# A change to a kernel

A Trainium2 kernel in raw Bass. Each change is traced through the code before it is run; then its result is given, and at the end why.

## The inputs

The reference program's inputs, by name, type and shape:

~~~text
x: float32 [2, 256, 64, 64]
L0_conv_gn_weight: float32 [256]
L0_conv_gn_bias: float32 [256]
L0_conv_qkv_weight: float32 [768, 256]
L0_conv_qkv_bias: float32 [768]
L0_conv_proj_weight: float32 [256, 256]
L0_conv_proj_bias: float32 [256]
L1_conv_gamma0: float32 [256]
L1_conv_beta0: float32 [256]
L1_conv_w0: float32 [256, 256, 3, 3]
L1_conv_gamma1: float32 [256]
L1_conv_beta1: float32 [256]
L1_conv_w1: float32 [256, 256, 3, 3]
~~~

## The kernel

This version passes the check below. Parts that the changes do not touch are left out, as marked.

~~~python
from contextlib import ExitStack
import numpy as np
import concourse.bass as bass
from concourse import mybir
ALU = mybir.AluOpType
ACT = mybir.ActivationFunctionType
F32 = mybir.dt.float32
F16 = mybir.dt.float16
AX = mybir.AxisListType
RMAX = bass.bass_isa.ReduceOp.max
P = 128
B, C, H, W = 2, 256, 64, 64
CB = C // P
HEADS = 4
HD = C // HEADS
GROUPS = 32
N = H * W
TB = 512
NB = N // TB
KT = N // P
QT = TB // P
UNITS = 2 * QT * NB
PBUF = 4
TAPS = 9
PW = W + 2
CR = 2 * TB // W
CT = CR * W
BLOCKS = H // CR
EPS = 1e-5
GN_EPS = BN_EPS = EPS
SHIFT = 32768.0
RANGE = 4096.0
GN_MAX = float(np.sqrt(C // GROUPS * N))
BN_MAX = float(np.sqrt(B * N))
GW, GB, QKVB, PB, BN0, BN1 = 0, 2, 4, 10, 12, 16
NPAR = 20
IDENT, GAVG, MASK = 0, P, 2 * P
NCONST = 2 * P + TB
POOL_TILES = {False: [kt for kt in range(KT) if kt % 4 != 3], True: [0, 1] + list(range(6, KT - 4, 3))}
DVE_TILES = {last: [kt for kt in range(KT) if kt not in POOL_TILES[last]] for last in (False, True)}
DVE_ADDS = {last: len(DVE_TILES[last]) for last in (False, True)}
POOL_ADDS = {last: len(POOL_TILES[last]) - 1 for last in (False, True)}
SPLITS = 4
THREE = [kt for kt in range(15) if kt % 4 in (1, 2)]
def units_of(kt):
    first = 2 * kt + sum(t < kt for t in THREE)
    if kt in THREE:
        return [first], [first + 1], [first + 2]
    return ([first], [], [first + 1]) if first < UNITS else ([], [], [])
PER_BATCH = 2 * (NB - 2) + NB
NORM_PARTS = {kt: n for n, kt in enumerate((15, 17, 18, 19, 21, 22, 23, 25))}
NP = len(NORM_PARTS)
def adds_until(kt, last):
    if kt in DVE_TILES[last]:
        return DVE_TILES[last].index(kt) + 1
    return max(POOL_TILES[last].index(kt), 1)
def adds_before(adds, pair, qb):
    return pair * ((NB - 1) * adds[False] + adds[True]) + qb * adds[False]
class Shared:
    pass
def build(nc, x, qkv_t, proj_t, w0_t, w1_t, par_d, const_d, out):
    x1_d = nc.dram_tensor("x1_scratch", (B, CB, P, N), F32, kind="Internal").ap()
    with ExitStack() as top:
        def sem(name):
            return top.enter_context(nc.semaphore(name))
        def sb(stack, name, shape, dt=F32):
            return stack.enter_context(nc.sbuf_tensor(name, shape, dt))
        ps = top.enter_context(nc.psum_tensor("ps", [P, 8, TB], F32))
# ... lines 69 to 80 left out
        gn_a = sb(top, "gn_a", [P, B * CB])
        gn_b = sb(top, "gn_b", [P, B * CB])
# ... lines 83 to 88 left out
        xt = sb(top, "xt", [P, 2, CB, TB])
        x_used = sem("x_used")
        x_in = [sem("x_in0"), sem("x_in1")]
        y_out = [sem("y_out0"), sem("y_out1")]
        pv_done = sem("pv_done")
        proj_ready = sem("proj_ready")
# ... lines 95 to 100 left out
        g.proj_w, g.ones, g.gn_a, g.gn_b, g.bound, g.fscale = proj_w, ones, gn_a, gn_b, bound, fscale
        g.exp_scale, g.qk_bias, g.proj_bias, g.bn_st, g.xt = exp_scale, qk_bias, proj_bias, bn_st, xt
        g.x_used, g.x_in, g.pv_done, g.proj_ready = x_used, x_in, pv_done, proj_ready
# ... lines 104 to 110 left out
            g.xn = sb(first, "xn", [P, 2, CB, TB])
# ... lines 112 to 115 left out
def sign_weights(nc, act, g, signs, layer, c):
    act.wait_ge(g.wf_in, 16 * (c + (layer * CB + 1)))
    nc.scalar.activation(signs[:, bass.ds(c, 1)].rearrange("p c t o -> p (c t o)"), g.wf[:],
                         ACT.Sign).then_inc(g.sign_done, 1)
    act.wait_ge(g.sign_done, c + (layer * CB + 1))
    nc.scalar.activation(g.wf[:], g.wf[:], ACT.Abs,
                         accum_out=g.wsum[:, layer, bass.ds(c, 1)]).then_inc(g.wsum_ready, 1)
def prologue(nc, x, qkv_t, proj_t, w0_t, par_d, const_d, g):
    par, const, ones = g.par, g.const, g.ones
    with ExitStack() as ctx:
        def sem(name):
            return ctx.enter_context(nc.semaphore(name))
        def sb(name, shape, dt=F32):
            return ctx.enter_context(nc.sbuf_tensor(name, shape, dt))
# ... lines 130 to 155 left out
        def _(sp):
            for i in range(B * CB):
                sp.dma_start(xf[:, i, :], x[i // CB, i % CB]).then_inc(xf_in[i], 16)
            for s in range(2):
                sp.dma_start(g.xn[:, s], x[0, :, :, s * TB:(s + 1) * TB].rearrange("c p n -> p c n")).then_inc(
                    g.xn_in[s], 16)
            sp.dma_start(g.wst[:].rearrange("p c j o -> p (c j o)"), qkv_t[0]).then_inc(g.w_staged, 16)
            sp.dma_start(g.wf[:], w0_t[0]).then_inc(g.wf_in, 16)
        @block.scalar
        def _(act):
            act.dma_start(wq[:].rearrange("p h c j o -> p h (c j o)"),
                          qkv_t.rearrange("h p n -> p h n")).then_inc(wq_in, 16)
            act.dma_start(par[:], par_d).then_inc(par_in, 16)
            act.dma_start(g.proj_w[:], proj_t.rearrange("c p o -> p c o")).then_inc(proj_in, 16)
            act.dma_start(const[:], const_d).then_inc(const_in, 16)
            act.wait_ge(wq_in, 16)
            nc.scalar.activation(wq_abs[:], wq[:], ACT.Abs).then_inc(wq_abs_ready, 1)
            act.wait_ge(var_ready, 1)
            nc.scalar.activation(std[:], var[:], ACT.Sqrt).then_inc(std_ready, 1)
# ... lines 175 to 189 left out
        def _(pe):
# ... lines 191 to 206 left out
            mm(g.ps[:, 1, 0:2 * B * CB], const[:, GAVG:GAVG + P], mv[:].rearrange("p a b -> p (a b)"),
               start=True, stop=True).then_inc(gmean_mm, 1)
            pe.wait_ge(dev_ready, 1)
            mm(g.ps[:, 2, 0:B * CB], const[:, GAVG:GAVG + P], dev[:], start=True, stop=True).then_inc(gdev_mm, 1)
            pe.sem_inc(g.pv_done, 1)
            pe.sem_inc(g.proj_ready, 4)
        @block.vector
        def _(dve):
            steps = [0]
            def step(ins):
                steps[0] += 1
                ins.then_inc(small, 1)
                dve.wait_ge(small, steps[0])
# ... lines 220 to 222 left out
            v.scalar_tensor_tensor(out=xnb[:], in0=apar[:, GW:GW + 2], scalar=GN_MAX, in1=apar[:, GB:GB + 2],
                                   op0=ALU.mult, op1=ALU.add).then_inc(xnb_ready, 1)
            bn = apar[:, BN0:BN0 + 8].rearrange("p (l k c) -> p l k c", l=2, k=2)
            step(v.scalar_tensor_tensor(out=cbound[:], in0=bn[:, :, 0, :], scalar=BN_MAX, in1=bn[:, :, 1, :],
                                        op0=ALU.mult, op1=ALU.add))
            def stats(i):
                dve.wait_ge(xf_in[i], 16)
                for n in range(NB):
                    last = v.bn_stats(gn_st[:, i, n, :], xf[:, i, n * TB:(n + 1) * TB])
                step(last)
                return v.bn_aggr(mv[:, i, :], gn_st[:, i].rearrange("p n s -> p (n s)"))
# ... lines 234 to 239 left out
            step(v.tensor_reduce(loc[:, 0:2], qkb[:].rearrange("p (j h) -> p j h", j=2), AX.X, ALU.max))
            v.tensor_reduce(loc[:, 2:4], cbound[:], AX.X, ALU.max).then_inc(loc_ready, 1)
            dve.wait_ge(gmean_mm, 1)
            step(v.tensor_copy(mvg[:].rearrange("p a b -> p (a b)"), g.ps[:, 1, 0:2 * B * CB]))
            step(v.tensor_tensor(tmp[:], mv[:, :, 0], mvg[:, :, 0], ALU.subtract))
            v.tensor_tensor(dev[:], tmp[:], tmp[:], ALU.mult).then_inc(dev_ready, 1)
            dve.wait_ge(bound_ready, 1)
            step(v.tensor_scalar(g.bound[:], g.bound[:], 1e-6, None, ALU.max))
# ... lines 248 to 254 left out
            v.scalar_tensor_tensor(out=var[:], in0=g.ps[:, 2, 0:B * CB], scalar=GN_EPS, in1=mvg[:, :, 1],
                                   op0=ALU.add, op1=ALU.add).then_inc(var_ready, 1)
            dve.wait_ge(std_ready, 1)
            step(v.reciprocal(var[:], std[:]))
# ... lines 259 to 264 left out
def attention(nc, x, qkv_t, w0_t, x1_d, g):
    xt, y32, wst, x1t = g.xt, g.y32, g.wst, g.y_tile
    k2, q2, own, other, xn = g.k2, g.q2, g.own, g.other, g.xn
    ident = g.const[:, IDENT:IDENT + P]
    mask = g.const[0:QT, MASK:MASK + TB].rearrange("p (a n) -> p a n", a=QT)
    with ExitStack() as ctx:
        def sem(name):
            return ctx.enter_context(nc.semaphore(name))
        def sb(name, shape, dt=F32):
            return ctx.enter_context(nc.sbuf_tensor(name, shape, dt))
# ... lines 275 to 282 left out
        rec = sb("rec", [P, TB])
        o_all = sb("o_all", [P, CB, N])
        pair_bias = sb("pair_bias", [P, 2])
        pair_gn = sb("pair_gn", [P, 2, CB])
        m_part = sb("m_part", [P, UNITS])
        m_max = sb("m_max", [P, 2 * QT])
        m_neg = sb("m_neg", [P, 2 * QT])
        ps_v = [g.ps_o, g.ps_misc]
        xn_ready = sem("xn_ready")
        y_ready = sem("y_ready")
        hi_ready = sem("hi_ready")
        split_done = sem("split_done")
        qlo_done = sem("qlo_done")
        v_copied = sem("v_copied")
        s_ready = sem("s_ready")
        exp_done = sem("exp_done")
        dve_add, pool_add = sem("dve_add"), sem("pool_add")
        tot_ready = sem("tot_ready")
        sum_ready = sem("sum_ready")
# ... lines 302 to 314 left out
        def cols(i, n=TB):
            return bass.ds(i * n, n)
        @block.sync
        def _(sp):
            def load(src, b, n, s, used):
                sp.wait_ge(g.x_used, used)
                sp.dma_start(xt[:, s], src[b, :, :, cols(n)].rearrange("c p n -> p c n")).then_inc(g.x_in[s], 16)
            def store(b, n, s):
                sp.wait_ge(x1_ready, (b * NB + n + 3) * CB)
                sp.dma_start(x1_d[b, :, :, cols(n)].rearrange("c p n -> p c n"), x1t[:, s]).then_inc(g.y_out[s], 16)
            for b in range(B):
                before = b * PER_BATCH
                for hp in range(2):
# ... lines 328 to 331 left out
                    if pair < B * 2 - 1:
                        sp.wait_ge(g.proj_ready, 4 + (pair + 1) * (3 * NB))
                        sp.dma_start(wst[:].rearrange("p c j o -> p (c j o)"),
                                     qkv_t[1 - hp]).then_inc(g.w_staged, 16)
# ... lines 336 to 345 left out
                if b < B - 1:
                    sp.wait_ge(g.wsum_ready, b + 1)
                    sp.dma_start(g.wf[:], w0_t[b + 1]).then_inc(g.wf_in, 16)
                for s in range(2):
                    store(b, NB - 2 + s, s)
        @block.gpsimd
        def _(pool):
            def split(b, hp, n2, s):
                pn = (b * 2 + hp) * NB + n2 * 2 + s
                pool.wait_ge(g.pv_done, 1 + (b * 2 + hp) * (NB * KT))
                pool.wait_ge(hi_ready, pn * 2 + 1)
                for h in range(2):
                    nc.gpsimd.tensor_tensor(q2[h][own[h], cols(n2 * 2 + s)], y32[own[h], s, 0],
                                            q1[h][own[h], cols(n2 * 2 + s)], ALU.subtract).then_inc(qlo_done, 1)
            def sums(pair, qb, first, last):
                it = pair * NB + qb
                tiles, base = POOL_TILES[last], adds_before(POOL_ADDS, pair, qb)
                for n in range(1, POOL_ADDS[last] + 1):
                    pool.wait_ge(exp_done, it * KT + (tiles[n] + 1))
                    if n > 1:
                        pool.wait_ge(pool_add, base + (n - 1))
                    elif first:
                        pool.wait_ge(sum_ready, it + 1)
                    else:
                        pool.wait_ge(tot_ready, pair * (NB - 1) + qb + 1)
                    a = prob[:, tiles[0] % PBUF] if n == 1 else acc_pool[:]
                    nc.gpsimd.tensor_tensor(acc_pool[:], a, prob[:, tiles[n] % PBUF], ALU.add).then_inc(pool_add, 1)
                if not last:
                    pool.wait_ge(pool_add, base + POOL_ADDS[last])
                    pool.wait_ge(dve_add, adds_before(DVE_ADDS, pair, qb) + DVE_ADDS[last])
                    nc.gpsimd.tensor_tensor(tot[:], acc_pool[:], acc_dve[:], ALU.add).then_inc(tot_ready, 1)
            pool.sem_inc(tot_ready, 1)
            pool.sem_inc(sum_ready, 1)
            pool.sem_inc(qlo_done, 4)
            with pool.Fori(0, B) as b:
                with pool.Fori(0, 2) as hp:
                    with pool.Fori(0, NB // 2) as n2:
                        for s in range(2):
                            split(b, hp, n2, s)
                    pair = b * 2 + hp
                    sums(pair, 0, True, False)
                    with pool.Fori(1, NB - 1) as qb:
                        sums(pair, qb, False, False)
                    sums(pair, NB - 1, False, True)
        @block.scalar
        def _(act):
            def project(b, hp, n2, s):
                pn = (b * 2 + hp) * NB + n2 * 2 + s
                for j, dst in enumerate((q1, k1)):
                    act.wait_ge(g.proj_ready, 4 + pn * 3 + j + 1)
                    if j:
                        act.wait_ge(split_done, SPLITS * (pn + 1))
                    else:
                        act.wait_ge(qlo_done, 2 + 2 * pn)
                    nc.scalar.activation(y32[:, s, j], g.ps_s[:, s, j], ACT.Identity,
                                         bias=pair_bias[:, j:j + 1],
                                         scale=g.fscale[:, j:j + 1]).then_inc(y_ready, 1)
                    act.wait_ge(y_ready, 4 + pn * 2 + (j + 1))
                    for h in range(2):
                        last = nc.scalar.activation(dst[h][own[h], cols(n2 * 2 + s)], y32[own[h], s, j], ACT.Copy)
                    if j:
                        for h in range(2):
                            last = nc.scalar.activation(k2[h][own[h], cols(n2 * 2 + s)], y32[own[h], s, j], ACT.Copy)
                    last.then_inc(hi_ready, 1)
            def softmax(pair, qb, first, last=False):
                it = pair * NB + qb
                for kt in range(KT):
# ... lines 413 to 422 left out
                if not first:
                    act.wait_ge(norm_done, it * NP)
                nc.scalar.activation(o_raw[:], g.ps_o, ACT.Copy).then_inc(o_copied, 1)
            act.sem_inc(split_done, 2 * SPLITS)
            act.sem_inc(y_ready, 4)
            with act.Fori(0, B) as b:
                with act.Fori(0, 2) as hp:
# ... lines 430 to 436 left out
                    for s in range(2):
                        act.wait_ge(g.xn_in[s], 16 * (b * 2 + hp + 1))
                        for c in range(CB):
                            nc.scalar.activation(xn[:, s, c], xn[:, s, c], ACT.Identity, bias=pair_gn[:, 1, c:c + 1],
                                                 scale=pair_gn[:, 0, c:c + 1]).then_inc(xn_ready, 1)
                    act.wait_ge(g.pv_done, 1 + it0 * KT)
                    with act.Fori(0, NB // 2) as n2:
# ... lines 444 to 451 left out
        def _(pe):
            mm = nc.tensor.matmul
            def project(b, hp, n2, s, maxima):
                it0 = (b * 2 + hp) * NB
                pn = it0 + n2 * 2 + s
                pe.wait_ge(g.w_staged, 16 * (b * 2 + hp + 1))
                pe.wait_ge(xn_ready, (pn + 1) * CB)
                pe.wait_ge(y_ready, 2 + pn * 2)
                if not maxima:
                    pe.wait_ge(x1_ready, (b * NB + 1 + s) * CB)
                for j in range(2):
                    for c in range(CB):
                        last = mm(g.ps_s[:, s, j], wst[:, c, j, :], xn[:, s, c, :], start=(c == 0), stop=(c == CB - 1))
                    last.then_inc(g.proj_ready, 1)
                    if maxima:
                        first_maxima(it0, n2 - 1, s, [2 * j, 2 * j + 1])
                pe.wait_ge(v_copied, 1 + pn)
                if not maxima:
                    pe.wait_ge(norm_done if s else o_copied, it0 * NP if s else it0)
                for t in range(QT):
                    for c in range(CB):
                        last = mm(ps_v[s][:, t * P:(t + 1) * P], xn[:, s, c, t * P:(t + 1) * P], wst[:, c, 2, :],
                                  start=(c == 0), stop=(c == CB - 1))
                    if maxima and t == 1:
                        first_maxima(it0, n2 - 1, s, [4, 5])
                last.then_inc(g.proj_ready, 1)
                if maxima:
                    first_maxima(it0, n2 - 1, s, [6, 7])
            def first_maxima(it, n2, s, units):
                if units[0] == 0:
                    pe.wait_ge(split_done, SPLITS * (it + n2 * 2 + s + 3))
                for n in units:
                    h, t = n // QT, n % QT
                    pe.wait_ge(mx_used, 1 + it * UNITS + (n2 * 2 + s) * (2 * QT) + n)
                    mm(g.ps_max[:, n % 2], q1[h][:, t * P:(t + 1) * P], k1[h][:, cols(n2 * 2 + s)],
                       start=True, stop=True).then_inc(mx_ready, 1)
            def next_maxima(it, qb, units):
                for u in units:
                    h, t, kb = u // (QT * NB), u // NB % QT, u % NB
                    pe.wait_ge(mx_used, 1 + it * UNITS + u)
                    mm(g.ps_max[:, u % 2], q1[h][:, bass.ds(qb * TB + t * P, P)], k1[h][:, kb * TB:(kb + 1) * TB],
                       start=True, stop=True).then_inc(mx_ready, 1)
            def max_rows(it):
                pe.wait_ge(m_neg_ready, it + 1)
                for h in range(2):
                    last = mm(g.ps_misc[0:QT, h * P:(h + 1) * P], m_neg[:, h * QT:(h + 1) * QT], ident,
                              start=True, stop=True)
                last.then_inc(m_rows, 1)
            def column_sums(pair, qb, last):
                if last:
                    pe.wait_ge(pool_add, adds_before(POOL_ADDS, pair, qb) + POOL_ADDS[True])
                    pe.wait_ge(dve_add, adds_before(DVE_ADDS, pair, qb) + DVE_ADDS[True])
                else:
                    pe.wait_ge(tot_ready, pair * (NB - 1) + qb + 2)
                parts = [acc_pool, acc_dve] if last else [tot]
                for part in parts:
                    for h in range(2):
                        ins = mm(g.ps_misc[own[h], :], g.ones[:, 0:HD], part[:, h * TB:(h + 1) * TB],
                                 start=(part is parts[0]), stop=(part is parts[-1]))
                ins.then_inc(sum_ready, 1)
            def values(it, kt, first):
                pe.wait_ge(exp_done, it * KT + (kt + 1))
                if kt == 0 and not first:
                    pe.wait_ge(o_copied, it)
                for h in range(2):
                    last = mm(g.ps_o[own[h], :], vals[:, kt, own[h]], prob[:, kt % PBUF, h * TB:(h + 1) * TB],
                              start=(kt == 0), stop=(kt == KT - 1))
                last.then_inc(g.pv_done, 1)
# ... lines 520 to 544 left out
            def output_projection(b, n2, s, later):
                pe.wait_ge(norm_done, b * (2 * NB * NP) + (2 * NB - later) * NP)
                pe.wait_ge(x1_ready, (b * NB + n2 * 2 + s + 1) * CB)
                for m in range(CB):
                    for c in range(CB):
                        last = mm(g.ps_s[:, s, m], g.proj_w[:, c, m * P:(m + 1) * P],
                                  o_all[:, c, cols(n2 * 2 + s)], start=(c == 0), stop=(c == CB - 1))
                last.then_inc(out_ready, 1)
            with pe.Fori(0, B) as b:
                with pe.Fori(0, 2) as hp:
# ... lines 555 to 561 left out
                    for s in range(2):
                        first_maxima(it0, NB // 2 - 1, s, range(2 * QT))
                    pe.wait_ge(qlo_done, 4 + 2 * (it0 + NB))
                    pe.wait_ge(v_copied, 2 + it0 + NB)
                    max_rows(it0)
# ... lines 567 to 577 left out
        @block.vector
        def _(dve):
            v = nc.vector
            dve.sem_inc(v_copied, 2)
            dve.sem_inc(mx_used, 2)
            dve.sem_inc(x1_ready, 2 * CB)
            dve.sem_inc(x1_used, 2 * CB)
            for s in range(2):
                dve.sem_inc(g.y_out[s], 16)
            def project(b, hp, n2, s):
                pn = (b * 2 + hp) * NB + n2 * 2 + s
                dve.wait_ge(g.x_in[s], b * (8 * PER_BATCH) + hp * (8 * (NB - 2)) + n2 * 16)
                dve.wait_ge(g.proj_ready, 1 + pn * 3)
                for c in range(CB):
                    i = bass.ds(b * CB + c, 1)
                    v.tensor_scalar(xn[:, s, c], xt[:, s, c], g.gn_a[:, i], g.gn_b[:, i],
                                    ALU.mult, ALU.add).then_inc(xn_ready, 1)
                dve.wait_ge(xn_ready, (pn + 1) * CB)
                dve.sem_inc(g.x_used, 1)
            def split_q(b, hp, n2, s):
                pn = (b * 2 + hp) * NB + n2 * 2 + s
                here = cols(n2 * 2 + s)
                dve.wait_ge(g.pv_done, 1 + (b * 2 + hp) * (NB * KT))
                dve.wait_ge(hi_ready, pn * 2 + 1)
                for h in range(2):
                    v.tensor_copy(q1[h][other[h], here], q1[h][own[h], here]).then_inc(split_done, 1)
            def split_k(b, hp, n2, s):
                pn = (b * 2 + hp) * NB + n2 * 2 + s
                here = cols(n2 * 2 + s)
                dve.wait_ge(hi_ready, pn * 2 + 2)
                for h in range(2):
                    v.tensor_tensor(k1[h][other[h], here], y32[own[h], s, 1], k1[h][own[h], here],
                                    ALU.subtract).then_inc(split_done, 1)
            def copy_v(b, hp, n2, s):
                pn = (b * 2 + hp) * NB + n2 * 2 + s
                dve.wait_ge(g.proj_ready, 4 + (pn + 1) * 3)
                v.tensor_copy(vals[:, bass.ds((n2 * 2 + s) * QT, QT), :],
                              ps_v[s].rearrange("p (t d) -> p t d", t=QT)).then_inc(v_copied, 1)
            def first_maxima(it, n2, s, units):
                for n in units:
                    dve.wait_ge(mx_ready, it * UNITS + (n2 * 2 + s) * (2 * QT) + (n + 1))
                    v.tensor_reduce(m_part[:, bass.ds(n2 * 2 + (n * NB + s), 1)], g.ps_max[:, n % 2], AX.X,
                                    ALU.max).then_inc(mx_used, 1)
            def project_step(b, hp, n2, s, last=False):
                it0 = (b * 2 + hp) * NB
                before, after = (n2 - 1 + s, 1 - s), (n2 + s, 1 - s)
                if not last:
                    project(b, hp, *after)
                first_maxima(it0, n2 - 1, s, [0, 1])
                split_q(b, hp, *before)
                first_maxima(it0, n2 - 1, s, [2, 3])
                split_k(b, hp, *before)
                first_maxima(it0, n2 - 1, s, [4, 5])
                copy_v(b, hp, *before)
                first_maxima(it0, n2 - 1, s, [6, 7])
            def next_maxima(it, units):
                for u in units:
                    dve.wait_ge(mx_ready, it * UNITS + (u + 1))
                    v.tensor_reduce(m_part[:, u:u + 1], g.ps_max[:, u % 2], AX.X, ALU.max).then_inc(mx_used, 1)
            def negate_max(it):
                dve.wait_ge(mx_used, 2 + it * UNITS + UNITS)
                v.tensor_reduce(m_max[:], m_part[:].rearrange("p (t k) -> p t k", k=NB), AX.X,
                                ALU.max).then_inc(m_max_done, 1)
                dve.wait_ge(m_max_done, it + 1)
                v.tensor_scalar(m_neg[:], m_max[:], -1.0 / SHIFT, None, ALU.mult).then_inc(m_neg_ready, 1)
            def write_max_rows(it, qb):
                dve.wait_ge(m_rows, it + 1)
                for h in range(2):
                    s0 = other[h].start
                    v.tensor_tensor(q2[h][s0:s0 + QT, cols(qb)].rearrange("p (a n) -> p a n", a=QT),
                                    g.ps_misc[0:QT, h * P:(h + 1) * P].unsqueeze(1).to_broadcast([QT, QT, P]),
                                    mask, ALU.mult).then_inc(q2_ready, 1)
            def normalize(it, hp, qb, part, parts):
                size = TB // parts
                c = slice(part * size, (part + 1) * size)
                if part == 0:
                    dve.wait_ge(sum_ready, it + 2)
                    dve.wait_ge(o_copied, it + 1)
                v.reciprocal(rec[:, c], g.ps_misc[:, c]).then_inc(rec_done, NP // parts)
                dve.wait_ge(rec_done, it * NP + (part + 1) * (NP // parts))
                v.tensor_tensor(o_all[:, bass.ds(hp, 1), bass.ds(qb * TB + part * size, size)].rearrange(
                    "p a n -> p (a n)"), o_raw[:, c], rec[:, c], ALU.mult).then_inc(norm_done, NP // parts)
            def query_block(it, pair, hp, qb, first, with_max):
                adds, tiles, base = 0, DVE_TILES[not with_max], adds_before(DVE_ADDS, pair, qb)
                for kt in range(KT + 1):
# ... lines 663 to 665 left out
                    if kt - 1 in tiles:
                        dve.wait_ge(exp_done, it * KT + kt)
                        tile = prob[:, (kt - 1) % PBUF]
                        if adds:
                            dve.wait_ge(dve_add, base + adds)
                            v.tensor_tensor(acc_dve[:], acc_dve[:], tile, ALU.add).then_inc(dve_add, 1)
                        else:
                            dve.wait_ge(sum_ready if first else tot_ready,
                                        it + 1 if first else pair * (NB - 1) + qb + 1)
                            v.tensor_copy(acc_dve[:], tile).then_inc(dve_add, 1)
# ... lines 676 to 682 left out
            def residual(b, n2, s):
                nn = b * NB + n2 * 2 + s
                dve.wait_ge(out_ready, nn + 1)
                dve.wait_ge(g.x_in[s], b * (8 * PER_BATCH) + 16 * (NB - 2) + (n2 + 1) * 16)
                dve.wait_ge(g.y_out[s], 16 * (b * (NB // 2) + n2 + 1))
                dve.wait_ge(x1_used, (nn + 1) * CB)
                for m in range(CB):
                    v.scalar_tensor_tensor(out=x1t[:, s, m], in0=g.ps_s[:, s, m],
                                           scalar=g.proj_bias[:, m:m + 1], in1=xt[:, s, m],
                                           op0=ALU.add, op1=ALU.add).then_inc(x1_ready, 1)
                dve.wait_ge(x1_ready, (nn + 3) * CB)
                dve.sem_inc(g.x_used, 1)
            def statistics(b, n2, s):
                nn = b * NB + n2 * 2 + s
                for m in range(CB):
                    v.bn_stats(g.bn_st[:, m, bass.ds(nn, 1), :].rearrange("p a s -> p (a s)"),
                               x1t[:, s, m]).then_inc(x1_used, 1)
            with dve.Fori(0, B) as b:
                with dve.Fori(0, 2) as hp:
                    pair = b * 2 + hp
                    it0 = pair * NB
                    split_q(b, hp, 0, 0)
                    split_k(b, hp, 0, 0)
                    copy_v(b, hp, 0, 0)
                    dve.wait_ge(xn_ready, (it0 + 2) * CB)
                    project(b, hp, 1, 0)
                    with dve.Fori(1, NB // 2 - 1) as n2:
                        for s in range(2):
                            project_step(b, hp, n2, s)
                    project_step(b, hp, NB // 2 - 1, 0)
                    project_step(b, hp, NB // 2 - 1, 1, True)
                    split_q(b, hp, NB // 2 - 1, 1)
                    split_k(b, hp, NB // 2 - 1, 1)
                    copy_v(b, hp, NB // 2 - 1, 1)
                    for s in range(2):
                        first_maxima(it0, NB // 2 - 1, s, range(2 * QT))
                    negate_max(it0)
                    write_max_rows(it0, 0)
                    query_block(it0, pair, hp, 0, True, True)
                    with dve.Fori(1, NB - 1) as qb:
# ... lines 723 to 734 left out
def convolutions(nc, x1_d, w1_t, out, g):
    with ExitStack() as ctx:
        def sem(name):
            return ctx.enter_context(nc.semaphore(name))
        def sb(name, shape, dt=F32):
            return ctx.enter_context(nc.sbuf_tensor(name, shape, dt))
        rows = sb("rows", [P, 2, CB, CR + 2, W])
        comb = sb("comb", [P, CB, 4, CR // 2, W])
        parts = sb("parts", [P, 2, CB, 2, 4, CR // 2, PW], F16)
# ... lines 744 to 755 left out
        bn_a = sb("bn_a", [P, 2, CB])
        bn_b = sb("bn_b", [P, 2, CB])
        signs = (g.signs0, signs1)
        res = [t[:].rearrange("p a c n -> p (a c n)").rearrange("p (m n) -> p m n", m=CB) for t in (g.xt, g.y_tile)]
        border = sem("border")
        small = sem("bn_small")
        bvar_ready, bstd_ready, bn_ready = sem("bvar_ready"), sem("bstd_ready"), sem("bn_ready")
        wsum_mm, scale_ready = sem("wsum_mm"), sem("scale_ready")
        wmid_step = sem("wmid_step")
        rows_in = [sem("rows_in0"), sem("rows_in1")]
        relu_done = sem("relu_done")
        zero_rows = sem("zero_rows")
        comb_done = sem("comb_done")
        hi_done, lo_done = sem("hi_done"), sem("lo_done")
        conv_ready = sem("conv_ready")
        half_done = sem("half_done")
        mid_done = sem("mid_done")
        conv_evac = sem("conv_evac")
        stats_done = sem("stats_done")
# ... lines 775 to 777 left out
        def where(k):
            b, q = k // BLOCKS % B, k % BLOCKS
            return b, q, max(q * CR - 1, 0), min((q + 1) * CR + 1, H)
        def slot_rows(k):
            b, q, first, end = where(k)
            return slice(first - (q * CR - 1), end - (q * CR - 1))
        @block.sync
        def _(sp):
            def load_rows(k):
                b, q, first, end = where(k)
                if k >= 2:
                    sp.wait_ge(comb_done, (k - 1) * CB)
                sp.dma_start(rows[:, k % 2, :, slot_rows(k), :].rearrange("p c r w -> p c (r w)"),
                             x1_d[b, :, :, first * W:end * W].rearrange("c p n -> p c n")).then_inc(rows_in[k % 2], 16)
            def load_weights(c):
                sp.wait_ge(g.wsum_ready, CB + c)
                sp.dma_start(g.wf[:], w1_t[c]).then_inc(g.wf_in, 16)
            def load_residual(k):
                b, q, _, _ = where(k)
                sp.dma_start(res[k % 2], x1_d[b, :, :, q * CT:(q + 1) * CT].rearrange("c p n -> p c n")).then_inc(
                    res_in[k % 2], 16)
            for b in range(B):
                for s in range(2):
                    sp.wait_ge(g.y_out[s], 16 + 16 * (b + 1) * NB // 2)
                for q in range(BLOCKS):
                    load_rows(b * BLOCKS + q)
# ... lines 804 to 807 left out
            for k in range(B * BLOCKS):
                b, q, _, _ = where(k)
                sp.wait_ge(res_done, (k + 1) * CB)
                sp.dma_start(out[b, :, :, q * CT:(q + 1) * CT].rearrange("c p n -> p c n"), res[k % 2]).then_inc(
                    res_out[k % 2], 16)
                if k + 2 < B * BLOCKS:
                    sp.wait_ge(res_out[k % 2], 16 * (k // 2 + 1))
                    load_residual(k + 2)
            for s in range(2):
                sp.wait_ge(res_out[s], 16 * B * BLOCKS // 2)
        @block.gpsimd
        def _(pool):
            edges = parts[:].rearrange("p s c h k r w -> p (s c h k r) w")
            nc.gpsimd.memset(edges[:, :, 0:1], 0.0).then_inc(border, 1)
            nc.gpsimd.memset(edges[:, :, PW - 1:PW], 0.0).then_inc(border, 1)
            for l in range(2):
                for c in range(CB):
                    pool.wait_ge(g.sign_done, l * CB + c + 1)
                    g0, g1, g2 = (signs[l][:, c, 3 * i:3 * (i + 1), :] for i in range(3))
                    plus, minus = wmid[:, l, c, 0], wmid[:, l, c, 1]
                    base = (l * CB + c) * 3
                    nc.gpsimd.tensor_tensor(minus, g0, g2, ALU.add).then_inc(wmid_step, 1)
                    pool.wait_ge(wmid_step, base + 1)
                    nc.gpsimd.tensor_tensor(plus, minus, g1, ALU.add).then_inc(wmid_step, 1)
                    pool.wait_ge(wmid_step, base + 2)
                    nc.gpsimd.tensor_tensor(minus, minus, g1, ALU.subtract).then_inc(wmid_step, 1)
            for k in range(B * BLOCKS):
                b, q, _, _ = where(k)
                pool.wait_ge(res_in[k % 2], 16 * (k // 2 + 1))
                for m in range(CB):
                    pool.wait_ge(conv_evac, CB + (B * BLOCKS + k) * CB + m + 1)
                    nc.gpsimd.tensor_tensor(res[k % 2][:, m], res[k % 2][:, m], hid[:, m, b, q * CT:(q + 1) * CT],
                                            ALU.add).then_inc(res_done, 1)
        @block.scalar
        def _(act):
            def relu(l, k):
                b, q, first, end = where(k)
                dst = rows[:, k % 2, :, slot_rows(k), :]
                if l == 0:
                    act.wait_ge(rows_in[k % 2], 16 * (k // 2 + 1))
                else:
                    act.wait_ge(comb_done, (k - 1) * CB)
                for c in range(CB):
                    src = dst[:, c] if l == 0 else hid[:, c, b, first * W:end * W].rearrange("p (r w) -> p r w", w=W)
                    nc.scalar.activation(dst[:, c], src, ACT.Relu, bias=bn_b[:, l, c:c + 1],
                                         scale=bn_a[:, l, c:c + 1]).then_inc(relu_done, 1)
            def split_hi(k):
                if k >= 2:
                    act.wait_ge(conv_ready, (k - 1) * CB)
                for c in range(CB):
                    act.wait_ge(comb_done, k * CB + c + 1)
                    nc.scalar.activation(parts[:, k % 2, c, 0].rearrange("p k r w -> p (k r) w")[:, :, 1:W + 1],
                                         comb[:, c].rearrange("p k r w -> p (k r) w"), ACT.Copy).then_inc(hi_done, 1)
            def half(l, k):
                for m in range(CB):
                    act.wait_ge(conv_ready, k * CB + m + 1)
                    act.wait_ge(mid_done, k * CB + m + 1)
                    nc.scalar.activation(half1[:, m], g.ps[:, 4 * m + 1, :], ACT.Copy,
                                         scale=cs[:, l, 1:2]).then_inc(half_done, 1)
            for l in range(2):
                act.wait_ge(bvar_ready, l + 1)
                nc.scalar.activation(bstd[:], bvar[:], ACT.Sqrt).then_inc(bstd_ready, 1)
# ... lines 870 to 884 left out
        def _(pe):
            def weights(l, c, pos, dx):
                if pos in (1, 2):
                    return wmid[:, l, c, pos - 1, dx]
                return signs[l][:, c, (0 if pos == 0 else 6) + dx]
            def products(l, k2, s):
                k = k2 * 2 + s + l * B * BLOCKS
                for m in range(CB):
                    pe.wait_ge(conv_evac, k * CB + (m + 1))
                    if m:
                        pe.wait_ge(scale_ready, l + 1)
                    for c in range(CB):
                        pe.wait_ge(lo_done, k * CB + (c + 1))
                        pe.wait_ge(wmid_step, (l * CB + c + 1) * 3)
                        for pos in range(4):
                            for dx in range(3):
                                for h in range(2):
                                    last = nc.tensor.matmul(
                                        g.ps[:, 4 * m + pos, :], weights(l, c, pos, dx)[:, m * P:(m + 1) * P],
                                        parts[:, s, c, h, pos, :, dx:dx + W],
                                        start=(c + dx + h == 0), stop=(c == CB - 1 and dx == 2 and h == 1))
                    last.then_inc(conv_ready, 1)
            pe.sem_inc(conv_evac, CB)
            for l in range(2):
                pe.wait_ge(g.wsum_ready, (l + 1) * CB)
# ... lines 910 to 920 left out
        def _(dve):
            v = nc.vector
            steps = [0]
            def step(ins):
                steps[0] += 1
                ins.then_inc(small, 1)
                dve.wait_ge(small, steps[0])
            def batch_norm(l):
                par, col = g.par, (BN0, BN1)[l]
                for m in range(CB):
                    step(v.bn_aggr(bmv[:, m, :], g.bn_st[:, m].rearrange("p n s -> p (n s)")))
                v.tensor_scalar(bvar[:], bmv[:, :, 1], BN_EPS, None, ALU.add).then_inc(bvar_ready, 1)
                dve.wait_ge(bstd_ready, l + 1)
                step(v.reciprocal(brs[:], bstd[:]))
                step(v.tensor_tensor(btmp[:], brs[:], par[:, col:col + 2], ALU.mult))
                step(v.tensor_scalar(bn_a[:, l, :], btmp[:], g.fscale[:, 2 + l:3 + l], None, ALU.mult))
                step(v.tensor_tensor(brs[:], bmv[:, :, 0], btmp[:], ALU.mult))
                step(v.tensor_tensor(btmp[:], par[:, col + 2:col + 4], brs[:], ALU.subtract))
                v.tensor_scalar(bn_b[:, l, :], btmp[:], g.fscale[:, 2 + l:3 + l], None, ALU.mult).then_inc(bn_ready, 1)
            def layer_scale(l):
                dve.wait_ge(wsum_mm, l + 1)
                step(v.tensor_scalar(wmean[:], g.ps[:, 7, 0:1], 1.0 / (C * C * TAPS * RANGE), None, ALU.mult))
                step(v.tensor_tensor(cs[:, l, 0:1], wmean[:], g.bound[:, 2 + l:3 + l], ALU.mult))
                for i, f in ((1, 0.5), (2, -0.5), (3, -1.0)):
                    last = v.tensor_scalar(cs[:, l, i:i + 1], cs[:, l, 0:1], f, None, ALU.mult)
                last.then_inc(scale_ready, 1)
                dve.wait_ge(scale_ready, l + 1)
            def combine(k):
                b, q, _, _ = where(k)
                slot = rows[:, k % 2]
                edge = 0 if q == 0 else CR + 1 if q == BLOCKS - 1 else None
                if edge is not None:
                    dve.wait_ge(comb_done, max(k - 1, 0) * CB)
                    v.memset(slot[:, :, edge, :], 0.0).then_inc(zero_rows, 1)
                    dve.wait_ge(zero_rows, 2 * (k // BLOCKS) + (1 if q == 0 else 2))
                if k:
                    dve.wait_ge(lo_done, k * CB)
                for c in range(CB):
                    dve.wait_ge(relu_done, k * CB + c + 1)
                    r = [slot[:, c, i:i + CR - 1:2, :] for i in range(4)]
                    for pos, (i, j, op) in enumerate(((0, 2, ALU.subtract), (1, 2, ALU.add), (2, 1, ALU.subtract),
                                                      (1, 3, ALU.subtract))):
                        last = v.tensor_tensor(comb[:, c, pos], r[i], r[j], op)
                    last.then_inc(comb_done, 1)
            def split_lo(k):
                for c in range(CB):
                    dve.wait_ge(hi_done, k * CB + c + 1)
                    hi, lo = (parts[:, k % 2, c, h].rearrange("p k r w -> p (k r) w")[:, :, 1:W + 1] for h in range(2))
                    v.tensor_tensor(lo, comb[:, c].rearrange("p k r w -> p (k r) w"), hi,
                                    ALU.subtract).then_inc(lo_done, 1)
            def evacuate(l, k):
                b, q, _, _ = where(k)
                for m in range(CB):
                    dve.wait_ge(half_done, k * CB + m + 1)
                    prod = g.ps[:, 4 * m:4 * m + 4, :].rearrange("p k (r w) -> p k r w", w=W)
                    dst = hid[:, m, b, q * CT:(q + 1) * CT].rearrange("p (r t w) -> p t r w", t=2, w=W)
                    for i in range(2):
                        last = v.scalar_tensor_tensor(out=mid[:, m, i], in0=g.ps[:, 4 * m + 2, :],
                                                      scalar=cs[:, l, 1 + i:2 + i], in1=half1[:, m],
                                                      op0=ALU.mult, op1=ALU.add)
                    last.then_inc(mid_done, 1)
                    dve.wait_ge(mid_done, (k + 1) * CB + m + 1)
                    for i in range(2):
                        last = v.scalar_tensor_tensor(out=dst[:, i], in0=prod[:, 3 * i],
                                                      scalar=cs[:, l, 3 * i:3 * i + 1],
                                                      in1=mid[:, m, i].rearrange("p (r w) -> p r w", w=W),
                                                      op0=ALU.mult, op1=ALU.add)
                    last.then_inc(conv_evac, 1)
                    dve.wait_ge(conv_evac, (k + 1) * CB + m + 1)
                    if l == 0:
                        for j in range(2):
                            n = q * 2 + j
                            v.bn_stats(g.bn_st[:, m, b * NB + n, :],
                                       hid[:, m, b, n * TB:(n + 1) * TB]).then_inc(stats_done, 1)
            dve.sem_inc(mid_done, CB)
            for l in range(2):
                if l:
                    dve.wait_ge(stats_done, B * NB * CB)
                batch_norm(l)
                k0, k1 = l * B * BLOCKS, (l + 1) * B * BLOCKS
                for k in range(k0, k1 + 1):
                    if k < k1:
                        combine(k)
                        split_lo(k)
                    if k == k0:
                        layer_scale(l)
                    else:
                        evacuate(l, k - 1)
def constants():
    c = np.zeros((P, NCONST), np.float32)
    c[:, IDENT:IDENT + P] = np.eye(P)
    size = C // GROUPS
    c[:, GAVG:GAVG + P] = np.kron(np.eye(P // size), np.ones((size, size))) / size
    for t in range(QT):
        c[t, MASK + t * P:MASK + (t + 1) * P] = 1.0
    return c
def columns(*vectors):
    return np.ascontiguousarray(np.concatenate([np.asarray(v).reshape(-1, P) for v in vectors]).T)
def kernel(**inputs):
# ... lines 1020 to 1034 left out
    args = [nc.dram_tensor(f"in_{k}", v.shape, F32, kind="ExternalInput").ap() for k, v in arrays.items()]
    args.append(nc.dram_tensor("out_y", (B, CB, P, N), F32, kind="ExternalOutput").ap())
# ... lines 1037 to 1040 left out
~~~

## The check

Each version is built for the chip and then run in the instruction-level simulator with its race detector on. The run must end, and the outputs must be finite and agree with the reference within bounds. A version can fail by a data race, a semaphore race, a deadlock, NaN or inf, wrong values, a read of memory that it has not written, or a refusal by the build. The simulator fills memory that was never written with NaN and refuses most reads of bytes that still belong to an earlier tile.

## Change 1, to the kernel above

~~~diff
--- before.py
+++ after.py
@@ -289,6 +289,7 @@
         m_neg = sb("m_neg", [P, 2 * QT])
         ps_v = [g.ps_o, g.ps_misc]
         xn_ready = sem("xn_ready")
+        xn_begun = sem("xn_begun")
         y_ready = sem("y_ready")
         hi_ready = sem("hi_ready")
         split_done = sem("split_done")
@@ -357,6 +358,17 @@
                 for h in range(2):
                     nc.gpsimd.tensor_tensor(q2[h][own[h], cols(n2 * 2 + s)], y32[own[h], s, 0],
                                             q1[h][own[h], cols(n2 * 2 + s)], ALU.subtract).then_inc(qlo_done, 1)
+            def normalize_input(b, hp, n2, s):
+                pn = (b * 2 + hp) * NB + n2 * 2 + s
+                pool.wait_ge(g.x_in[s], b * (8 * PER_BATCH) + hp * (8 * (NB - 2)) + n2 * 16)
+                pool.wait_ge(g.proj_ready, 1 + pn * 3)
+                pool.wait_ge(qlo_done, 2 + 2 * pn)
+                pool.sem_inc(xn_begun, 1)
+                for c in range(CB):
+                    nc.gpsimd.tensor_scalar(xn[:, s, c], xt[:, s, c], pair_gn[:, 0, c:c + 1], pair_gn[:, 1, c:c + 1],
+                                            ALU.mult, ALU.add).then_inc(xn_ready, 1)
+                pool.wait_ge(xn_ready, (pn + 1) * CB)
+                pool.sem_inc(g.x_used, 1)
             def sums(pair, qb, first, last):
                 it = pair * NB + qb
                 tiles, base = POOL_TILES[last], adds_before(POOL_ADDS, pair, qb)
@@ -379,10 +391,14 @@
             pool.sem_inc(qlo_done, 4)
             with pool.Fori(0, B) as b:
                 with pool.Fori(0, 2) as hp:
-                    with pool.Fori(0, NB // 2) as n2:
+                    pair = b * 2 + hp
+                    with pool.Fori(0, NB // 2 - 1) as n2:
                         for s in range(2):
                             split(b, hp, n2, s)
-                    pair = b * 2 + hp
+                            pool.wait_ge(xn_ready, (pair * NB + 2) * CB)
+                            normalize_input(b, hp, n2 + 1, s)
+                    for s in range(2):
+                        split(b, hp, NB // 2 - 1, s)
                     sums(pair, 0, True, False)
                     with pool.Fori(1, NB - 1) as qb:
                         sums(pair, qb, False, False)
@@ -584,16 +600,6 @@
             dve.sem_inc(x1_used, 2 * CB)
             for s in range(2):
                 dve.sem_inc(g.y_out[s], 16)
-            def project(b, hp, n2, s):
-                pn = (b * 2 + hp) * NB + n2 * 2 + s
-                dve.wait_ge(g.x_in[s], b * (8 * PER_BATCH) + hp * (8 * (NB - 2)) + n2 * 16)
-                dve.wait_ge(g.proj_ready, 1 + pn * 3)
-                for c in range(CB):
-                    i = bass.ds(b * CB + c, 1)
-                    v.tensor_scalar(xn[:, s, c], xt[:, s, c], g.gn_a[:, i], g.gn_b[:, i],
-                                    ALU.mult, ALU.add).then_inc(xn_ready, 1)
-                dve.wait_ge(xn_ready, (pn + 1) * CB)
-                dve.sem_inc(g.x_used, 1)
             def split_q(b, hp, n2, s):
                 pn = (b * 2 + hp) * NB + n2 * 2 + s
                 here = cols(n2 * 2 + s)
@@ -618,11 +624,9 @@
                     dve.wait_ge(mx_ready, it * UNITS + (n2 * 2 + s) * (2 * QT) + (n + 1))
                     v.tensor_reduce(m_part[:, bass.ds(n2 * 2 + (n * NB + s), 1)], g.ps_max[:, n % 2], AX.X,
                                     ALU.max).then_inc(mx_used, 1)
-            def project_step(b, hp, n2, s, last=False):
+            def project_step(b, hp, n2, s):
                 it0 = (b * 2 + hp) * NB
-                before, after = (n2 - 1 + s, 1 - s), (n2 + s, 1 - s)
-                if not last:
-                    project(b, hp, *after)
+                before = (n2 - 1 + s, 1 - s)
                 first_maxima(it0, n2 - 1, s, [0, 1])
                 split_q(b, hp, *before)
                 first_maxima(it0, n2 - 1, s, [2, 3])
@@ -704,13 +708,9 @@
                     split_q(b, hp, 0, 0)
                     split_k(b, hp, 0, 0)
                     copy_v(b, hp, 0, 0)
-                    dve.wait_ge(xn_ready, (it0 + 2) * CB)
-                    project(b, hp, 1, 0)
-                    with dve.Fori(1, NB // 2 - 1) as n2:
+                    with dve.Fori(1, NB // 2) as n2:
                         for s in range(2):
                             project_step(b, hp, n2, s)
-                    project_step(b, hp, NB // 2 - 1, 0)
-                    project_step(b, hp, NB // 2 - 1, 1, True)
                     split_q(b, hp, NB // 2 - 1, 1)
                     split_k(b, hp, NB // 2 - 1, 1)
                     copy_v(b, hp, NB // 2 - 1, 1)
@@ -762,7 +762,7 @@
         bvar_ready, bstd_ready, bn_ready = sem("bvar_ready"), sem("bstd_ready"), sem("bn_ready")
         wsum_mm, scale_ready = sem("wsum_mm"), sem("scale_ready")
         wmid_step = sem("wmid_step")
-        rows_in = [sem("rows_in0"), sem("rows_in1")]
+        rows_in = [[sem(f"rows_in{s}{c}") for c in range(CB)] for s in range(2)]
         relu_done = sem("relu_done")
         zero_rows = sem("zero_rows")
         comb_done = sem("comb_done")
@@ -786,9 +786,10 @@
             def load_rows(k):
                 b, q, first, end = where(k)
                 if k >= 2:
-                    sp.wait_ge(comb_done, (k - 1) * CB)
-                sp.dma_start(rows[:, k % 2, :, slot_rows(k), :].rearrange("p c r w -> p c (r w)"),
-                             x1_d[b, :, :, first * W:end * W].rearrange("c p n -> p c n")).then_inc(rows_in[k % 2], 16)
+                    sp.wait_ge(comb_done, (k - 1) * CB * 4)
+                for c in range(CB):
+                    sp.dma_start(rows[:, k % 2, c, slot_rows(k), :].rearrange("p r w -> p (r w)"),
+                                 x1_d[b, c, :, first * W:end * W]).then_inc(rows_in[k % 2][c], 16)
             def load_weights(c):
                 sp.wait_ge(g.wsum_ready, CB + c)
                 sp.dma_start(g.wf[:], w1_t[c]).then_inc(g.wf_in, 16)
@@ -843,11 +844,11 @@
             def relu(l, k):
                 b, q, first, end = where(k)
                 dst = rows[:, k % 2, :, slot_rows(k), :]
-                if l == 0:
-                    act.wait_ge(rows_in[k % 2], 16 * (k // 2 + 1))
-                else:
-                    act.wait_ge(comb_done, (k - 1) * CB)
                 for c in range(CB):
+                    if l == 0:
+                        act.wait_ge(rows_in[k % 2][c], 16 * (k // 2 + 1))
+                    else:
+                        act.wait_ge(comb_done, (k - 1) * CB * 4)
                     src = dst[:, c] if l == 0 else hid[:, c, b, first * W:end * W].rearrange("p (r w) -> p r w", w=W)
                     nc.scalar.activation(dst[:, c], src, ACT.Relu, bias=bn_b[:, l, c:c + 1],
                                          scale=bn_a[:, l, c:c + 1]).then_inc(relu_done, 1)
@@ -855,9 +856,10 @@
                 if k >= 2:
                     act.wait_ge(conv_ready, (k - 1) * CB)
                 for c in range(CB):
-                    act.wait_ge(comb_done, k * CB + c + 1)
-                    nc.scalar.activation(parts[:, k % 2, c, 0].rearrange("p k r w -> p (k r) w")[:, :, 1:W + 1],
-                                         comb[:, c].rearrange("p k r w -> p (k r) w"), ACT.Copy).then_inc(hi_done, 1)
+                    for pos in range(4):
+                        act.wait_ge(comb_done, (k * CB + c) * 4 + pos + 1)
+                        nc.scalar.activation(parts[:, k % 2, c, 0, pos, :, 1:W + 1], comb[:, c, pos],
+                                             ACT.Copy).then_inc(hi_done, 1)
             def half(l, k):
                 for m in range(CB):
                     act.wait_ge(conv_ready, k * CB + m + 1)
@@ -894,9 +896,9 @@
                     if m:
                         pe.wait_ge(scale_ready, l + 1)
                     for c in range(CB):
-                        pe.wait_ge(lo_done, k * CB + (c + 1))
                         pe.wait_ge(wmid_step, (l * CB + c + 1) * 3)
                         for pos in range(4):
+                            pe.wait_ge(lo_done, k * (CB * 4) + (c * 4 + pos + 1))
                             for dx in range(3):
                                 for h in range(2):
                                     last = nc.tensor.matmul(
@@ -950,24 +952,21 @@
                 slot = rows[:, k % 2]
                 edge = 0 if q == 0 else CR + 1 if q == BLOCKS - 1 else None
                 if edge is not None:
-                    dve.wait_ge(comb_done, max(k - 1, 0) * CB)
+                    dve.wait_ge(comb_done, max(k - 1, 0) * CB * 4)
                     v.memset(slot[:, :, edge, :], 0.0).then_inc(zero_rows, 1)
                     dve.wait_ge(zero_rows, 2 * (k // BLOCKS) + (1 if q == 0 else 2))
-                if k:
-                    dve.wait_ge(lo_done, k * CB)
                 for c in range(CB):
                     dve.wait_ge(relu_done, k * CB + c + 1)
+                    if k:
+                        dve.wait_ge(lo_done, ((k - 1) * CB + c + 1) * 4)
                     r = [slot[:, c, i:i + CR - 1:2, :] for i in range(4)]
                     for pos, (i, j, op) in enumerate(((0, 2, ALU.subtract), (1, 2, ALU.add), (2, 1, ALU.subtract),
                                                       (1, 3, ALU.subtract))):
-                        last = v.tensor_tensor(comb[:, c, pos], r[i], r[j], op)
-                    last.then_inc(comb_done, 1)
-            def split_lo(k):
-                for c in range(CB):
-                    dve.wait_ge(hi_done, k * CB + c + 1)
-                    hi, lo = (parts[:, k % 2, c, h].rearrange("p k r w -> p (k r) w")[:, :, 1:W + 1] for h in range(2))
-                    v.tensor_tensor(lo, comb[:, c].rearrange("p k r w -> p (k r) w"), hi,
-                                    ALU.subtract).then_inc(lo_done, 1)
+                        v.tensor_tensor(comb[:, c, pos], r[i], r[j], op).then_inc(comb_done, 1)
+                    for pos in range(4):
+                        dve.wait_ge(hi_done, (k * CB + c) * 4 + pos + 1)
+                        hi, lo = (parts[:, k % 2, c, h, pos, :, 1:W + 1] for h in range(2))
+                        v.tensor_tensor(lo, comb[:, c, pos], hi, ALU.subtract).then_inc(lo_done, 1)
             def evacuate(l, k):
                 b, q, _, _ = where(k)
                 for m in range(CB):
@@ -1001,7 +1000,6 @@
                 for k in range(k0, k1 + 1):
                     if k < k1:
                         combine(k)
-                        split_lo(k)
                     if k == k0:
                         layer_scale(l)
                     else:
~~~

### Trace

1. The hunks, in order.
 - `xn_begun = sem("xn_begun")` is added.
 - Pool gains `normalize_input`, touching `xn`, `xt`, `pair_gn`, `xn_ready`, `x_used`, `xn_begun`.
 - Pool's loop interleaves `split` and `normalize_input`, and the last two splits are peeled.
 - DVE loses `project` and its calls; its `n2` loop becomes `Fori(1, NB // 2)`.
 - `rows_in` becomes one semaphore per slot and chunk; `load_rows` issues one DMA per `c`; `relu` waits inside the `c` loop.
 - `comb_done`, `hi_done`, `lo_done` count four per chunk; `split_hi`, `products` and `combine` follow, and `split_lo` is folded into `combine`.

2. Is `xn_begun` needed by anyone? It is incremented once per `normalize_input`, and no printed line waits on it. A semaphore without a waiter blocks nothing; it does no work.

3. Are the new Pool operands legal? `xn[:, s, c]` and `xt[:, s, c]` are [P, 512] fp32 in SBUF, and `pair_gn[:, 0, c:c + 1]` is [P, 1] in SBUF. No PSUM is touched, which is what the Trainium skill's GPSIMD engine reference forbids.

4. Who writes `pair_gn` before Pool reads it? The writer is in left-out lines. ACT reads it as `scale` and `bias` for both slots and then increments `xn_ready`; Pool waits `xn_ready >= (pair*NB+2)*CB`, so Pool reads the values ACT used. The scale and bias indices match ACT's. The next rewrite follows Pool's last read: Pool's `xn_ready` feeds PE's projection, whose `proj_ready` ACT waits for before its softmax.

5. Can Pool overwrite `xn` too early? Trip pn = 2: `proj_ready >= 7 = 4 + 3`, so projection 0 is whole, slot 0. pn = 3: 10, projections 0 and 1. pn = 7: 22 = 4 + 18, projections 0 to 5. The slot's previous reader has always finished. For input, `x_in[s]` with b = 0, hp = 0, n2 = 1 is 16, the first load; hp = 1 adds 48, three loads; b = 1 adds 160, ten loads. All agree with 6 + 6 + 8 loads per batch.

6. Is `xn_ready` now met by mixed increments? ACT adds 2*CB per pair and Pool waits for these before adding. Pool then waits `(pn+1)*CB` after each pair of writes. ACT's next pair adds only after its softmaxes, which depend on all projections, the last six of the pair having waited for Pool. The values are ordered.

7. Does the Pool loop deadlock? `split(0,0)` needs `hi_ready` for pn = 0, then `normalize_input(1,0)` needs projection 0; PE's projection 2 needs that. `qlo_done >= 2 + 2*2 = 6` is Pool's own split 0. Middle: `split(1,0)` needs projection 2, already fed. Last: after `normalize_input(3,1)`, splits 6 and 7 need projections 6 and 7, both fed. ACT's `qlo_done >= 2 + 2*pn` needs splits up to pn-2, earlier on Pool. No cycle appears.

8. What went with DVE's `project`? The waits on `x_in`, `proj_ready`, `xn_ready`. The remaining DVE work has its own: `split_q` on `pv_done` and `hi_ready`, `split_k` on `hi_ready`, `copy_v` on `proj_ready`, `first_maxima` on `mx_ready`, `residual` on `x_in`. `project_step` for n2 = 1..3 gives the same six trips as before.

9. `x_used` now has two incrementers: Pool, and DVE in `residual`. Can a load's wait be met by either?
 - Within a batch, Pool's twelve increments precede its `sums`, hence `tot_ready`, hence every residual.
 - Across batches, residual 7 of batch 0 makes count 20, by `dve.sem_inc(g.x_used, 1)`. Pool's first increment in batch 1 follows `normalize_input(1,0,1,0)`, which needs projection 16. PE gates that by `x1_ready >= 9*CB`, only residuals 0 to 6.
 - Its load follows `store(b, NB - 2 + s, s)` on the sync queue, which waits `x1_ready >= 10*CB`. Residual 7's data are therefore finished and `xt` slot 1 is safe, but DVE's increment comes just after.
 - The order rests on the `used` value of batch 1's first load: 20 closes it, while 19 would leave the next load's wait for 20 open to either engine. The load lines in the sync block are left out, so this stays an open risk, not a finding.

10. `rows_in` per chunk: slot k%2 gets 16 per chunk per load, and `relu` waits `16 * (k // 2 + 1)` on that chunk. `load_rows` waits `(k-1)*CB*4`: k = 2 needs 8, which is combine 0; k = 7 needs 48, combines 0 to 5. Each row semaphore has one load in flight, since a second into the slot waits for combine, which waits for relu.

11. New counts, k = 0, c = 0, pos = 0: DVE makes `comb_done` 1, ACT waits 1 and makes `hi_done` 1, DVE waits 1 and writes lo, and PE waits `lo_done >= 1`. For k = 3, c = 1, pos = 2: (3*2+1)*4+3 = 31 in `comb_done`, `hi_done` and the PE wait 3*8+(4+2+1) = 31. Last, k = 15, c = 1, pos = 3: 128 everywhere. The same-engine read of `comb` by the lo subtract is closed through ACT: `hi_done` implies `comb_done`, a completion.

12. Can `comb[:, c]` be overwritten early? For k = 1, c = 0 the wait is `lo_done >= 4`, c = 1 is 8; lo followed hi, so both readers are finished. `parts` slot reuse keeps `conv_ready >= (k-1)*CB` on ACT, and DVE's lo follows ACT's hi. `r` reads need `relu_done`, still per chunk.

13. Does DVE now waiting for hi of chunk 0 before combining chunk 1 hang? `relu(k)` covers both chunks without a wait on combine k: layer 1 waits `(k-1)*CB*4`. `split_hi` chunk 0 needs `comb_done` of chunk 0 and, for k >= 2, `conv_ready >= (k-1)*CB`, convolution k-2, whose evacuation precedes combine k on DVE. ACT's loop order is left out; `half(k-1)` needs convolution k-1 and earlier evacuations, which precede combine k on DVE, so either order progresses.

14. PSUM groups: bank `4*m + pos` opens with `c + dx + h == 0` and closes at the last product, as before; the per-`pos` wait only moves. Shapes [P, 8, 64] match on both sides in the split and lo operands.

15. Weighing: every buffer handover traced closes, and no count is stale in the printed lines. The riskiest new access is the shared `x_used` at the batch edge, data-safe through the sync queue's `x1_ready` wait; a semaphore race there is the only fault in sight, possible but not shown. Pool's `xn` write is closed by `pool.wait_ge(g.proj_ready, 1 + pn * 3)`. The forecast is a pass.

Verdict before the run: it passes the check (chance of passing: 62 in 100).

### Result

The version failed with a semaphore race.

~~~text
SemaphoreRace: Pool (I-580) increments semaphore 100:x_used from 22 to 23 and is not ordered after SP (I-7808)'s wait for it >= 22, which can be met by DVE (I-5755) (incremented it to 22) and also by this update: on hardware the wait may pass after either.
~~~

## Trying a fix

Step 9 left this open: `x_used` takes Pool's update to 23 beside residual 7's DVE update to 22, with SP waiting for 22. Its counts sit two lower, likely from a left-out start value. Pool needs an event that DVE signals after residual 7; batch 1's first `split_q` supplies one.

~~~diff
--- before.py
+++ after.py
@@ -397,4 +397,5 @@
                             split(b, hp, n2, s)
                             pool.wait_ge(xn_ready, (pair * NB + 2) * CB)
+                            pool.wait_ge(split_done, SPLITS * (pair * NB + 2) + 2)
                             normalize_input(b, hp, n2 + 1, s)
                     for s in range(2):
~~~

`split_done` starts at 8 and gains 4 per block, so `SPLITS * (pair * NB + 2) + 2` is reached by the pair's first `split_q`. DVE issues that after the previous batch's residuals, so Pool's update to 23 follows DVE's to 22. That `split_q` needs only `pv_done` and `hi_ready`, so no cycle arises. Later `split_done` updates stay on DVE. The remaining risk is a second race, or residuals placed unexpectedly in the left-out lines. Chance of passing: 82 in 100.

The patched version passed the check.

The run confirms that waiting for the pair's first `split_q` removes the reported race; the patched version was not run on a chip. The patch cures the fault with more order than needed: the order matters at the batch edge, yet the wait holds Pool's first `normalize_input` of every pair behind DVE's first `split_q` of that pair. That the residuals precede it in DVE's order rests on left-out lines.

## Why change 1 failed

A semaphore race arises when an increment that a wait did not count can meet the wait in place of one that it counted, and is ordered neither after the wait nor after the increments it counted. In the printed lines of the passing kernel DVE alone increments `x_used`, from `project` and `residual`, so program order supplied this. Change 1 moves the increments of `project` to Pool, and nothing orders Pool's update to 23 after SP's wait for 22 or after DVE's update to 22.

On a chip, harm is unlikely (not run). In the printed order `store(b, NB - 2 + s, s)` waits `x1_ready` 10*CB on the sync queue, so residual 7 has read `xt` before a later load there.

The trace in hindsight. Step 9 reached the right place and then let it go. It said residual 7 "makes count 20", which assumes that `x_used` starts at 0; the message's numbers imply a start of 2. It named the failing pattern, shifted by two: "19 would leave the next load's wait for 20 open to either engine". It then left this as an open risk because the load lines are left out, and step 15 played it down as data-safe. Data safety does not answer a semaphore race.

The printed code favoured the failing branch. `xt` has two slots: residual 6 is the last reader of slot 0 and residual 7 of slot 1, so the count for the slot 0 load need not include residual 7's increment. Before its increment `normalize_input` waits on `x_in[s]`, `proj_ready`, `qlo_done` and its own `xn_ready`, and by the message none of these follows DVE's last `dve.sem_inc(g.x_used, 1)`. Step 8 listed the removed waits but not the single-engine order of increments that went with `project`. Step 15 named this as the only fault in sight and should have made it the forecast. The first bullet of step 9 holds: within a batch Pool's twelve increments precede the residuals. The patched version supplies the missing order at the other handover, from DVE back to Pool.

To carry over. When a change moves some increments of a counting semaphore to a second engine, check at each handover between the engines, for every wait that does not count the new increment, that this increment is ordered after that wait or after the increments that the wait counts, the other engine's last one included. Data kept safe by another semaphore does not order the count.
